# A change to a kernel

A Trainium2 kernel in Tile for eight cores. Each change is traced through the code before it is run; then its result is given, and at the end why.

## The inputs

From the reference program:

~~~python
kernel_name = 'mk_adj_resnorm_d2_adj_128_ea44a4'
_drawn_inputs = setup_float32
def setup_float32(seed: int = 0):
    np.random.seed(seed)
    _w = jnp.asarray
    def _rec_inputs():
        import jax
        import jax.numpy as jnp
        _gk = jax.random.key(0)
        x = -0.000929 + 1 * jax.random.normal(jax.random.fold_in(_gk, 1), (8192, 128), jnp.float32)
        _w = (1.0 + jnp.arange(8192, dtype=jnp.float32)) ** -0.5
        _w = _w / _w.mean()
        _pij = jnp.clip(0.000976562 * _w[:, None] * _w[None, :], 0.0, 1.0)
        _a = jax.random.uniform(jax.random.fold_in(_gk, 2), (8192, 8192)) < _pij
        _a = jnp.logical_or(_a, jnp.swapaxes(_a, -1, -2))
        _a = jnp.logical_or(_a, jnp.eye(8192, dtype=bool))
        _af = _a.astype(jnp.float32)
        _af = _af * jax.random.uniform(jax.random.fold_in(_gk, 3), (8192, 8192), jnp.float32, 0.05, 5.41998)
        adj = _af
        return x, adj
    x, adj = _rec_inputs()
    def _L0_gnn_setup():
        import jax, jax.numpy as jnp
        import numpy as np
        IN_F, OUT_F = (128, 128)
        R, LEV, N = (2, 2, 8192)
        JD = (R - 1) * LEV + 1
        key = jax.random.key(0)
        ks = jax.random.split(key, 7)
        x = jax.random.normal(ks[0], (N, IN_F), dtype=jnp.float32)
        d_list = jax.random.uniform(ks[1], (JD, N), dtype=jnp.float32)
        U = jax.random.normal(ks[2], (N, N), dtype=jnp.float32)
        Vt = jax.random.normal(ks[3], (N, N), dtype=jnp.float32)
        bound = float(np.sqrt(6.0 / (IN_F + OUT_F)))
        weight = jax.random.uniform(ks[4], (IN_F, OUT_F), dtype=jnp.float32, minval=-bound, maxval=bound)
        filt = jax.random.uniform(ks[5], (JD, N), dtype=jnp.float32, minval=0.9, maxval=1.1)
        bias = jnp.zeros((OUT_F,), dtype=jnp.float32)
        return {'x': x, 'd_list': d_list, 'U': U, 'Vt': Vt, 'weight': weight, 'filt': filt, 'bias': bias}
    _L0_gnn_all = _L0_gnn_setup()
    _L0_gnn_in = {k: v for k, v in _L0_gnn_all.items() if k in ('d_list', 'weight', 'filt', 'bias', )}
    del _L0_gnn_all
    def _L1_gnn_setup():
        import jax, jax.numpy as jnp
        import numpy as np
        N, E, D = (8192, 8192, 128)
        key = jax.random.key(0)
        k1, k2 = jax.random.split(key)
        X = jax.random.normal(k1, (N, D), dtype=jnp.float32)
        H = jax.random.uniform(k2, (N, E), dtype=jnp.float32)
        return {'X': X, 'H': H}
    _L1_gnn_all = _L1_gnn_setup()
    _L1_gnn_in = {k: v for k, v in _L1_gnn_all.items() if k in ()}
    del _L1_gnn_all
    return {
        "x": x,
        "adj": adj,
        "L0_gnn_d_list": _L0_gnn_in["d_list"],
        "L0_gnn_weight": _L0_gnn_in["weight"],
        "L0_gnn_filt": _L0_gnn_in["filt"],
        "L0_gnn_bias": _L0_gnn_in["bias"],
    }
def setup_float32(seed=0):
    import zlib
    import numpy as np
    out = dict(_drawn_inputs(seed))
    spreads = {'L0_gnn_bias': (0.0, 0.1)}
    factors = {}
    for name, (base, spread) in spreads.items():
        noise = np.random.default_rng([zlib.crc32(name.encode()), seed]).standard_normal(out[name].shape)
        drawn = base * np.exp(spread * noise) if base else spread * noise
        out[name] = jnp.asarray(drawn.astype(out[name].dtype))
    for name, factor in factors.items():
        out[name] = (out[name] * factor).astype(out[name].dtype)
    return out
def setup_inputs():
    return {k: jnp.asarray(v).astype(jnp.bfloat16) for k, v in setup_float32(0).items()}
~~~

## The kernel

This version passes the check below.

~~~python
import concourse.bass as bass
import concourse.tile as tile
from concourse import mybir
from concourse.replica_groups import get_cc_xor_peer_info
BF = mybir.dt.bfloat16
F32 = mybir.dt.float32
ALU = mybir.AluOpType
ACTF = mybir.ActivationFunctionType
GROUPS = [list(range(8))]
P = 128
KB = 1024
EPS = 1e-5
TINY = 2.938735877055719e-39
PEO = {mybir.EngineType.PE}
def input_shard_spec():
    ax = ("core_a", "core_b", "hbm")
    return {
        "L0_gnn_d_list": (None, ax),
        "L0_gnn_filt": (None, ax),
    }
def kernel(tc, ins, outs):
    nc = tc.nc
    x, adj = ins["x"], ins["adj"]
    dl, fl = ins["L0_gnn_d_list"], ins["L0_gnn_filt"]
    w, bias = ins["L0_gnn_weight"], ins["L0_gnn_bias"]
    out = outs[0]
    sync_dep = mybir.DependencyInfo(mybir.DependencyClass.Sync, mybir.DependencyReason.DATA)
    with (
        tc.sbuf_pool(name="big", bufs=1) as big,
        tc.sbuf_pool(name="small", bufs=1) as sm,
        tc.psum_pool(name="ps", bufs=1) as pp,
    ):
        at = [big.tile([P, 32, P, 2], BF, name=f"at{k}", offset=16 * KB * k) for k in range(8)]
        xt = big.tile([P, 32, 256], BF, name="xt", offset=128 * KB)
        NST = 5
        STG = 144 * KB
        z = [big.tile([P, 8, P], BF, name=f"z{k}", offset=164 * KB + 2 * KB * k) for k in range(8)]
        h = [big.tile([P, 4, 8, 130], BF, name=f"h{g}", offset=180 * KB + g * 8320) for g in range(2)]
        zl = [sm.tile([P, P], BF, name=f"zl{k}", tag="zl", bufs=2) for k in range(8)]
        hl = [sm.tile([P, 4, P], BF, name=f"hl{g}") for g in range(2)]
        yt = [sm.tile([P, P], BF, name=f"yt{k}") for k in range(2)]
        wt = sm.tile([P, P], BF, name="wt")
        ones = sm.tile([1, P], BF, name="ones")
        zeros = sm.tile([1, P], BF, name="zeros")
        sT = sm.tile([P, 8, 32], F32, name="sT")
        xb = sm.tile([P, 8, P], F32, name="xb")
        epst = sm.tile([P, 1], F32, name="epst")
        warm = sm.tile([P, 1], F32, name="warm")
        LATE = 112 * KB
        dd = big.tile([P, 3, 4, 64], BF, name="dd", offset=LATE)
        ff = big.tile([P, 3, 4, 64], BF, name="ff", offset=LATE + 1536)
        s3 = big.tile([P, 3, 256], F32, name="s3", offset=LATE + 3 * KB)
        s4 = big.tile([P, 256], F32, name="s4", offset=LATE + 6 * KB)
        bt = big.tile([1, P], BF, name="bt", offset=LATE + 7 * KB)
        bsb = big.tile([P, P], F32, name="bsb", offset=LATE + 8 * KB)
        xo = big.tile([P, 4, 256], BF, name="xo", offset=LATE + 9 * KB)
        xv = x[:, :].rearrange("(r m q e) f -> r q m (e f)", r=8, m=32, q=16, e=2)
        for r in range(8):
            nc.scalar.dma_start(out=xt[16 * r : 16 * r + 16, 0:16], in_=xv[r][:, 0:16])
        pid = nc.sync.partition_id()
        arow = adj[bass.ds(pid * 1024, 1024), :].rearrange("(c s q e) (d j) -> c e s d q j", c=4, s=4, q=32, e=2, d=4)
        acol = adj[:, bass.ds(pid * 1024, 1024)].rearrange("(r c p e) j -> c e p r j", r=8, c=4, p=P, e=2)
        ov = out[:, :].rearrange("(r c p e) f -> c p r (e f)", r=8, c=4, p=P, e=2)
        rows = []
        def throttle(d, q, n):
            if len(q) >= n:
                tc.add_manual_dep(d.ins, q[-n].ins.name, sync_dep, reason="throttle")
            q.append(d)
        def load_chunk(k):
            for c in range(4):
                n = 4 * k + c
                st = big.tile([P, 2048], BF, name=f"st{n}", offset=STG + 4 * KB * (n % NST))
                throttle(nc.sync.dma_start(out=st[:], in_=arow[k // 2, k % 2, c]), rows, 3)
                nc.vector.transpose(
                    at[k][:].rearrange("p m i e -> p m (i e)").bitcast(F32)[:, :, 32 * c : 32 * c + 32],
                    st[:].bitcast(F32).rearrange("p (a m q) -> p m a q", a=2, q=16),
                )
        nc.gpsimd.memset(epst[:], EPS)
        nc.gpsimd.memset(dd[:], 0.0)
        nc.gpsimd.memset(ff[:], 0.0)
        nc.gpsimd.memset(ones[:], 1.0)
        nc.gpsimd.memset(zeros[:], 0.0)
        for g in range(2):
            nc.gpsimd.memset(h[g][:, :, :, 128:130], 1.0)
        load_chunk(0)
        for r in range(8):
            nc.sync.dma_start(out=xt[16 * r : 16 * r + 16, 16:32], in_=xv[r][:, 16:32])
        for c in range(4):
            for t, src in ((dd, dl), (ff, fl)):
                nc.gpsimd.dma_start(out=t[32 * c : 32 * c + 1], in_=src[:, :].rearrange("l (k a j) -> a l k j", k=4, a=4)[c].unsqueeze(0))
        nc.gpsimd.dma_start(out=wt[:], in_=w[:, :])
        nc.gpsimd.dma_start(out=bt[:], in_=bias[:].unsqueeze(0))
        nc.vector.tensor_tensor(s3[:], dd[:].rearrange("p l k j -> p l (k j)"), ff[:].rearrange("p l k j -> p l (k j)"), ALU.mult)
        nc.vector.tensor_tensor(s3[:], s3[:], dd[:].rearrange("p l k j -> p l (k j)"), ALU.mult)
        nc.vector.tensor_tensor(s4[:], s3[:, 0, :], s3[:, 1, :], ALU.add)
        nc.vector.tensor_tensor(s4[:], s4[:], s3[:, 2, :], ALU.add)
        nc.vector.transpose(sT[:].rearrange("p (c e) q -> p c e q", e=2), s4[:].rearrange("p (c q e) -> p c e q", c=4, e=2))
        ps2 = [pp.tile([P, 4, P], F32, name=f"ps2_{g}") for g in range(2)]
        py2 = pp.tile([P, 2, 512], F32, name="py2", tag="py", bufs=1)
        def stage1(k):
            py = py2[:, k % 2, 0:P]
            for n in range(64):
                nc.tensor.matmul(py, xt[:, n // 2, 128 * (n % 2) : 128 * (n % 2) + 128], at[k][:, n // 2, :, n % 2], start=(n == 0), stop=(n == 63))
            nc.scalar.copy(yt[k % 2][:], py)
        def zmat(k, cc):
            pz = pp.tile([P, P], F32, name=f"pz{k}", tag="pz", bufs=1)
            nc.tensor.matmul(pz[:], yt[k % 2][:], wt[:], start=True, stop=True)
            nc.scalar.activation(zl[k][:], pz[:], ACTF.Copy, scale=sT[:, k, 0:1])
            cc.remote_dma_broadcast_einops(z[k][:], zl[k][:], remote_sem=cc.sems[k], repeat="R (a q) f -> S (R q) a f", sizes={"q": 16})
            cc.wait_inc(cc.sems[k], 16, acquire=[z[k][:]])
        def unit2(i, kz):
            for a in range(8):
                nc.tensor.matmul(
                    ps2[i // 4][:, i % 4, :],
                    at[i][:, 8 * (kz // 2) + a, :, kz % 2],
                    z[kz][:, a, :],
                    start=False,
                    stop=(kz == 7 and a == 7),
                    skip_group_check=True,
                )
        nc.scalar.activation(warm[:], epst[:], ACTF.Sqrt)
        with tc.collective(replica_groups=GROUPS, shared_outs=[t[:] for t in z], sems=8) as cc:
            pb = pp.tile([P, P], F32, name="pb", tag="pz", bufs=1)
            nc.tensor.matmul(pb[:], ones[:], bt[:], start=True, stop=True)
            nc.scalar.copy(bsb[:], pb[:])
            for k in range(1, 7):
                load_chunk(k)
                if k == 2:
                    nc.sync.dma_start(out=xo[:], in_=x[bass.ds(pid * 1024, 1024), :].rearrange("(c p e) f -> p c (e f)", c=4, e=2))
                    nc.gpsimd.tensor_tensor(xb[:], xo[:].rearrange("p c (e f) -> p (c e) f", e=2), bsb[:].unsqueeze(1).to_broadcast([P, 8, P]), ALU.add)
            load_chunk(7)
            with tc.manual_schedule(engines=PEO):
                for g in range(2):
                    nc.tensor.matmul(ps2[g][:].rearrange("p a b -> p (a b)"), zeros[:], zeros[:, 0:1].to_broadcast([1, 512]), start=True, stop=False, skip_group_check=True)
                todo = []
                budget = {1: 2, 2: 4, 3: 5, 4: 5, 5: 5, 6: 5, 7: 2}
                for k in range(8):
                    stage1(k)
                    todo += [(i, k - 1) for i in range(k)] if k else []
                    todo += [(k, j) for j in range(k)]
                    nb = budget.get(k, 0)
                    todo.sort(key=lambda t: (t[0] // 4, t[1], t[0]))
                    for u in todo[: nb // 2]:
                        unit2(*u)
                    zmat(k, cc)
                    for u in todo[nb // 2 : nb]:
                        unit2(*u)
                    todo = todo[nb:]
                n0 = sum(1 for u in todo if u[0] < 4) + 10
                todo = todo[:n0] + [(i, 7) for i in range(4)] + todo[n0:] + [(i, 7) for i in range(4, 8)]
                for u in todo:
                    unit2(*u)
        soff = [144 * KB, 128 * KB] + [16 * KB * k for k in range(6)]
        slab = {}
        def load_slab(k, r0, nr, c0, nc_, off):
            t = big.tile([P, nr, nc_], BF, name=f"slab{k}_{r0}_{c0}", offset=off)
            throttle(nc.sync.dma_start(out=t[:], in_=acol[k // 2, k % 2][:, r0 : r0 + nr, c0 : c0 + nc_]), rows, 3)
            for r in range(nr):
                for blk in range(c0 // 128, (c0 + nc_) // 128):
                    cl = 256 * (blk // 2) - c0 + blk % 2
                    slab[k, r0 + r, blk] = t[:, r, cl : cl + 255 : 2]
        for k in range(6):
            for r in (4, 6, 0, 2) if k == 0 else (0, 2, 4, 6):
                load_slab(k, r, 2, 0, 1024, soff[k] + 2 * KB * r)
        for b in range(2):
            for k in (6, 7):
                for r in (0, 4):
                    load_slab(k, r, 4, 512 * b, 512, soff[k] + 8 * KB * b + KB * r)
        t1 = [big.tile([P, 4, P], F32, name=f"t1_{g}", offset=160 * KB + 2 * KB * g) for g in range(2)]
        h32 = [big.tile([P, 4, P], F32, name=f"h32_{g}", offset=LATE + 2 * KB * g) for g in range(2)]
        def ln(t, n, dst, nm):
            st6 = sm.tile([P, n, 6], F32, name=f"st6{nm}")
            mv = sm.tile([P, n, 2], F32, name=f"mv{nm}")
            rs = sm.tile([P, n], F32, name=f"rs{nm}")
            for q in range(n):
                nc.vector.bn_stats(st6[:, q, :], t[:, q, :])
            for q in range(n):
                nc.vector.bn_aggr(mv[:, q, :], st6[:, q, :])
            nc.scalar.activation(rs[:], mv[:, :, 1], ACTF.Sqrt, bias=epst[:, 0:1])
            nc.vector.reciprocal(rs[:], rs[:])
            for q in range(n):
                nc.vector.tensor_scalar(dst(q), t[:, q, :], mv[:, q, 0:1], rs[:, q : q + 1], ALU.subtract, ALU.mult)
            return mv, rs
        with tc.collective(replica_groups=GROUPS, shared_outs=[t[:, :, :, 0:128] for t in h], sems=2) as cc:
            for g in range(2):
                nc.vector.tensor_tensor(t1[g][:], ps2[g][:], xb[:, 4 * g : 4 * g + 4, :], ALU.add)
                mv, rs = ln(t1[g], 4, lambda q: hl[g][:, q, :], f"a{g}")
                cc.remote_dma_broadcast_einops(h[g][:, :, :, 0:128], hl[g][:], remote_sem=cc.sems[g], repeat="R p k f -> S p k R f")
                cc.wait_inc(cc.sems[g], 16, acquire=[h[g][:]])
                for q in range(4):
                    nc.gpsimd.tensor_scalar(h32[g][:, q, :], t1[g][:, q, :], mv[:, q, 0:1], rs[:, q : q + 1], ALU.subtract, ALU.mult)
        y = [big.tile([P, 4, P], F32, name=f"y{b}", offset=LATE + 8 * KB + 2 * KB * b) for b in range(2)]
        ob = [big.tile([P, 2, P], BF, name=f"ob{g}", offset=LATE + 12 * KB + 512 * g) for g in range(4)]
        og = [big.tile([P, 8, 256], BF, name=f"og{g}", offset=96 * KB + 4 * KB * g) for g in range(4)]
        with tc.collective(replica_groups=GROUPS, shared_outs=[t[:] for t in og], sems=4) as cc:
            def gather(g):
                for arm in tc.SwitchCoreId([mybir.EngineType.Pool]):
                    rank = arm.logical % 8
                    to = get_cc_xor_peer_info(arm.logical, rank, node_id_4=arm.node_id_4)
                    cc.remote_dma(
                        og[g][:, rank],
                        ob[g][:].rearrange("p a f -> p (a f)"),
                        remote_sem=cc.sems[g],
                        pid=to.peer_pid,
                        routing_id=to.peer_routing_id,
                        dma_engine_mask=to.peer_dma_mask,
                    )
                    if rank == 0:
                        n = sum(get_cc_xor_peer_info(arm.logical + r, r, node_id_4=arm.node_id_4).peer_dma_mask.bit_count() for r in range(8))
                        cc.wait_inc(cc.sems[g], n, acquire=[og[g][:]])
                nc.sync.dma_start(out=ov[g], in_=og[g][:], cond=pid == 0)
            with tc.manual_schedule(engines=PEO):
                ps3 = [pp.tile([P, 2, 512], F32, name=f"ps3_{b}", tag=("ps3", "py")[b], bufs=1) for b in range(2)]
                for g in range(4):
                    nc.tensor.matmul(ps3[g // 2][:, g % 2, 0:258], zeros[:], zeros[:, 0:1].to_broadcast([1, 258]), start=True, stop=False, skip_group_check=True)
                def kt3(k, r, blks):
                    for blk in blks:
                        nc.tensor.matmul(
                            ps3[blk // 4][:, blk // 2 % 2, 129 * (blk % 2) : 129 * (blk % 2) + 129],
                            slab[k, r, blk],
                            h[k // 4][:, k % 4, r, 0:129],
                            start=False,
                            stop=(k == 7 and r == 7),
                            skip_group_check=True,
                        )
                for k in range(6):
                    for r in range(8):
                        kt3(k, r, range(8))
                for b in range(2):
                    for k in (6, 7):
                        for r in range(8):
                            kt3(k, r, range(4 * b, 4 * b + 4))
            for b in range(2):
                pv = ps3[b][:, :, 0:258].rearrange("p g (e f) -> p g e f", e=2)
                deg = pv[:, :, :, 128]
                m = sm.tile([P, 2, 2], F32, name=f"m{b}")
                inv = sm.tile([P, 2, 2], F32, name=f"inv{b}")
                nc.vector.tensor_scalar(m[:], deg, TINY, None, ALU.is_le)
                nc.vector.scalar_tensor_tensor(m[:], deg, -TINY, m[:], ALU.is_ge, ALU.mult)
                nc.vector.tensor_tensor(inv[:], deg, m[:], ALU.add)
                nc.vector.reciprocal(inv[:], inv[:])
                nc.vector.scalar_tensor_tensor(inv[:], m[:], 0.0, inv[:], ALU.is_equal, ALU.mult)
                st6 = sm.tile([P, 4, 6], F32, name=f"st6y{b}")
                mv = sm.tile([P, 4, 2], F32, name=f"mvy{b}")
                rs = sm.tile([P, 4], F32, name=f"rsy{b}")
                nm = sm.tile([P, 2], F32, name=f"nmy{b}")
                for g in range(2):
                    two = slice(2 * g, 2 * g + 2)
                    for q in range(2):
                        nc.vector.scalar_tensor_tensor(y[b][:, 2 * g + q, :], pv[:, g, q, 0:128], inv[:, g, q : q + 1], h32[b][:, 2 * g + q, :], ALU.mult, ALU.add)
                    for q in range(2 * g, 2 * g + 2):
                        nc.vector.bn_stats(st6[:, q, :], y[b][:, q, :])
                    for q in range(2 * g, 2 * g + 2):
                        nc.vector.bn_aggr(mv[:, q, :], st6[:, q, :])
                    nc.scalar.activation(rs[:, two], mv[:, two, 1], ACTF.Sqrt, bias=epst[:, 0:1])
                    nc.vector.reciprocal(rs[:, two], rs[:, two])
                    if g == 0:
                        nc.vector.scalar_tensor_tensor(nm[:], mv[:, two, 0], -1.0, rs[:, two], ALU.mult, ALU.mult)
                    for q in range(2):
                        if g == 0:
                            nc.scalar.activation(ob[2 * b][:, q, :], y[b][:, q, :], ACTF.Identity, scale=rs[:, q : q + 1], bias=nm[:, q : q + 1])
                        else:
                            nc.vector.tensor_scalar(ob[2 * b + 1][:, q, :], y[b][:, 2 + q, :], mv[:, 2 + q, 0:1], rs[:, 2 + q : 3 + q], ALU.subtract, ALU.mult)
                    gather(2 * b + g)
~~~

## The check

Each version is built for the chip and then run in the instruction-level simulator with its race detector on. The run must end, and the outputs must be finite and agree with the reference within bounds. A version can fail by a data race, a semaphore race, a deadlock, NaN or inf, wrong values, a read of memory that it has not written, or a refusal by the build. The simulator fills memory that was never written with NaN and refuses most reads of bytes that still belong to an earlier tile. Tile gives a tile its slot at its first write; tiles of one tag take their slots in the order in which the code first writes them, while other ready work may be reordered; a deadlock over slots is found when the kernel is built. The race detector takes semaphore waits and drains, with what follows from them, as order. Queue order serves between TensorE's matmuls and transposes, except in the row-tile case below; on another engine it does not order a compute instruction's write after an earlier compute instruction's read, whatever the distance. It also counts as data races, when nothing orders them, two engines on one PSUM bank and 32-partition quadrant, reads included; two matmuls from different row tiles of one tiling mode into one bank and quadrant; and two Pool instructions in which different Q7 cores both read or both write the same 16 partitions, the cores being counted from each operand's start partition. A wait on an engine's compute instruction covers its earlier compute instructions. Most reads of SBUF or PSUM bytes last written under another tensor's name are refused, padding included.

## Change 1, to the kernel above

~~~diff
--- before.py
+++ after.py
@@ -1,3 +1,4 @@
+import contextlib
 import concourse.bass as bass
 import concourse.tile as tile
 from concourse import mybir
@@ -97,15 +98,19 @@
         nc.vector.transpose(sT[:].rearrange("p (c e) q -> p c e q", e=2), s4[:].rearrange("p (c q e) -> p c e q", c=4, e=2))
         ps2 = [pp.tile([P, 4, P], F32, name=f"ps2_{g}") for g in range(2)]
         py2 = pp.tile([P, 2, 512], F32, name="py2", tag="py", bufs=1)
+        wps = pp.tile([P, 512], F32, name="wps", tag="pz", bufs=1)
+        wsb = big.tile([P, P], BF, name="wsb", offset=LATE + 14 * KB)
+        nc.gpsimd.memset(wsb[:], 0.0)
         def stage1(k):
             py = py2[:, k % 2, 0:P]
             for n in range(64):
                 nc.tensor.matmul(py, xt[:, n // 2, 128 * (n % 2) : 128 * (n % 2) + 128], at[k][:, n // 2, :, n % 2], start=(n == 0), stop=(n == 63))
             nc.scalar.copy(yt[k % 2][:], py)
+        last_zl = [None]
         def zmat(k, cc):
             pz = pp.tile([P, P], F32, name=f"pz{k}", tag="pz", bufs=1)
             nc.tensor.matmul(pz[:], yt[k % 2][:], wt[:], start=True, stop=True)
-            nc.scalar.activation(zl[k][:], pz[:], ACTF.Copy, scale=sT[:, k, 0:1])
+            last_zl[0] = nc.scalar.activation(zl[k][:], pz[:], ACTF.Copy, scale=sT[:, k, 0:1])
             cc.remote_dma_broadcast_einops(z[k][:], zl[k][:], remote_sem=cc.sems[k], repeat="R (a q) f -> S (R q) a f", sizes={"q": 16})
             cc.wait_inc(cc.sems[k], 16, acquire=[z[k][:]])
         def unit2(i, kz):
@@ -119,42 +124,49 @@
                     skip_group_check=True,
                 )
         nc.scalar.activation(warm[:], epst[:], ACTF.Sqrt)
+        order = contextlib.ExitStack()
+        order.enter_context(tc.manual_schedule(engines=PEO))
         with tc.collective(replica_groups=GROUPS, shared_outs=[t[:] for t in z], sems=8) as cc:
-            pb = pp.tile([P, P], F32, name="pb", tag="pz", bufs=1)
-            nc.tensor.matmul(pb[:], ones[:], bt[:], start=True, stop=True)
-            nc.scalar.copy(bsb[:], pb[:])
             for k in range(1, 7):
                 load_chunk(k)
                 if k == 2:
                     nc.sync.dma_start(out=xo[:], in_=x[bass.ds(pid * 1024, 1024), :].rearrange("(c p e) f -> p c (e f)", c=4, e=2))
+            load_chunk(7)
+            for g in range(2):
+                nc.tensor.matmul(ps2[g][:].rearrange("p a b -> p (a b)"), zeros[:], zeros[:, 0:1].to_broadcast([1, 512]), start=True, stop=False, skip_group_check=True)
+            for i in range(20):
+                nc.tensor.matmul(wps[:], wsb[:], at[0][:, 0:16, 0:32, 0], start=True, stop=True)
+            todo = []
+            budget = {1: 2, 2: 4, 3: 5, 4: 5, 5: 5, 6: 5, 7: 2}
+            for k in range(8):
+                stage1(k)
+                todo += [(i, k - 1) for i in range(k)] if k else []
+                todo += [(k, j) for j in range(k)]
+                nb = budget.get(k, 0)
+                todo.sort(key=lambda t: (t[0] // 4, t[1], t[0]))
+                for u in todo[: min(1, nb)]:
+                    unit2(*u)
+                zmat(k, cc)
+                if k == 3:
+                    pb = pp.tile([P, P], F32, name="pb", tag="pz", bufs=1)
+                    nc.tensor.matmul(pb[:], ones[:], bt[:], start=True, stop=True)
+                    nc.scalar.copy(bsb[:], pb[:])
                     nc.gpsimd.tensor_tensor(xb[:], xo[:].rearrange("p c (e f) -> p (c e) f", e=2), bsb[:].unsqueeze(1).to_broadcast([P, 8, P]), ALU.add)
-            load_chunk(7)
-            with tc.manual_schedule(engines=PEO):
-                for g in range(2):
-                    nc.tensor.matmul(ps2[g][:].rearrange("p a b -> p (a b)"), zeros[:], zeros[:, 0:1].to_broadcast([1, 512]), start=True, stop=False, skip_group_check=True)
-                todo = []
-                budget = {1: 2, 2: 4, 3: 5, 4: 5, 5: 5, 6: 5, 7: 2}
-                for k in range(8):
-                    stage1(k)
-                    todo += [(i, k - 1) for i in range(k)] if k else []
-                    todo += [(k, j) for j in range(k)]
-                    nb = budget.get(k, 0)
-                    todo.sort(key=lambda t: (t[0] // 4, t[1], t[0]))
-                    for u in todo[: nb // 2]:
-                        unit2(*u)
-                    zmat(k, cc)
-                    for u in todo[nb // 2 : nb]:
-                        unit2(*u)
-                    todo = todo[nb:]
-                n0 = sum(1 for u in todo if u[0] < 4) + 10
-                todo = todo[:n0] + [(i, 7) for i in range(4)] + todo[n0:] + [(i, 7) for i in range(4, 8)]
-                for u in todo:
+                for u in todo[1:nb]:
                     unit2(*u)
+                todo = todo[nb:]
+            n0 = sum(1 for u in todo if u[0] < 4) + 4
+            todo = todo[:n0] + [(i, 7) for i in range(4)] + todo[n0:] + [(i, 7) for i in range(4, 8)]
+            for u in todo:
+                unit2(*u)
         soff = [144 * KB, 128 * KB] + [16 * KB * k for k in range(6)]
         slab = {}
         def load_slab(k, r0, nr, c0, nc_, off):
             t = big.tile([P, nr, nc_], BF, name=f"slab{k}_{r0}_{c0}", offset=off)
-            throttle(nc.sync.dma_start(out=t[:], in_=acol[k // 2, k % 2][:, r0 : r0 + nr, c0 : c0 + nc_]), rows, 3)
+            d = nc.sync.dma_start(out=t[:], in_=acol[k // 2, k % 2][:, r0 : r0 + nr, c0 : c0 + nc_])
+            if k == 1 and r0 > 0:
+                tc.add_manual_dep(d.ins, last_zl[0].ins.name, sync_dep, reason="let the last z go first")
+            throttle(d, rows, 3)
             for r in range(nr):
                 for blk in range(c0 // 128, (c0 + nc_) // 128):
                     cl = 256 * (blk // 2) - c0 + blk % 2
@@ -162,10 +174,9 @@
         for k in range(6):
             for r in (4, 6, 0, 2) if k == 0 else (0, 2, 4, 6):
                 load_slab(k, r, 2, 0, 1024, soff[k] + 2 * KB * r)
-        for b in range(2):
+        for g in range(4):
             for k in (6, 7):
-                for r in (0, 4):
-                    load_slab(k, r, 4, 512 * b, 512, soff[k] + 8 * KB * b + KB * r)
+                load_slab(k, 0, 8, 256 * g, 256, soff[k] + 4 * KB * g)
         t1 = [big.tile([P, 4, P], F32, name=f"t1_{g}", offset=160 * KB + 2 * KB * g) for g in range(2)]
         h32 = [big.tile([P, 4, P], F32, name=f"h32_{g}", offset=LATE + 2 * KB * g) for g in range(2)]
         def ln(t, n, dst, nm):
@@ -189,7 +200,7 @@
                 cc.wait_inc(cc.sems[g], 16, acquire=[h[g][:]])
                 for q in range(4):
                     nc.gpsimd.tensor_scalar(h32[g][:, q, :], t1[g][:, q, :], mv[:, q, 0:1], rs[:, q : q + 1], ALU.subtract, ALU.mult)
-        y = [big.tile([P, 4, P], F32, name=f"y{b}", offset=LATE + 8 * KB + 2 * KB * b) for b in range(2)]
+        y = [big.tile([P, 2, P], F32, name=f"y{g}", offset=LATE + 8 * KB + KB * g) for g in range(4)]
         ob = [big.tile([P, 2, P], BF, name=f"ob{g}", offset=LATE + 12 * KB + 512 * g) for g in range(4)]
         og = [big.tile([P, 8, 256], BF, name=f"og{g}", offset=96 * KB + 4 * KB * g) for g in range(4)]
         with tc.collective(replica_groups=GROUPS, shared_outs=[t[:] for t in og], sems=4) as cc:
@@ -209,56 +220,47 @@
                         n = sum(get_cc_xor_peer_info(arm.logical + r, r, node_id_4=arm.node_id_4).peer_dma_mask.bit_count() for r in range(8))
                         cc.wait_inc(cc.sems[g], n, acquire=[og[g][:]])
                 nc.sync.dma_start(out=ov[g], in_=og[g][:], cond=pid == 0)
-            with tc.manual_schedule(engines=PEO):
-                ps3 = [pp.tile([P, 2, 512], F32, name=f"ps3_{b}", tag=("ps3", "py")[b], bufs=1) for b in range(2)]
-                for g in range(4):
-                    nc.tensor.matmul(ps3[g // 2][:, g % 2, 0:258], zeros[:], zeros[:, 0:1].to_broadcast([1, 258]), start=True, stop=False, skip_group_check=True)
-                def kt3(k, r, blks):
-                    for blk in blks:
-                        nc.tensor.matmul(
-                            ps3[blk // 4][:, blk // 2 % 2, 129 * (blk % 2) : 129 * (blk % 2) + 129],
-                            slab[k, r, blk],
-                            h[k // 4][:, k % 4, r, 0:129],
-                            start=False,
-                            stop=(k == 7 and r == 7),
-                            skip_group_check=True,
-                        )
-                for k in range(6):
+            ps3 = [pp.tile([P, 2, 129], F32, name=f"ps3_{g}", tag=("py" if g == 3 else f"ps3_{g}"), bufs=1) for g in range(4)]
+            for g in range(4):
+                nc.tensor.matmul(ps3[g][:].rearrange("p a b -> p (a b)"), zeros[:], zeros[:, 0:1].to_broadcast([1, 258]), start=True, stop=False, skip_group_check=True)
+            def kt3(k, r, blks):
+                for blk in blks:
+                    nc.tensor.matmul(
+                        ps3[blk // 2][:, blk % 2, :],
+                        slab[k, r, blk],
+                        h[k // 4][:, k % 4, r, 0:129],
+                        start=False,
+                        stop=(k == 7 and r == 7),
+                        skip_group_check=True,
+                    )
+            for k in range(6):
+                for r in range(8):
+                    kt3(k, r, range(8))
+            for g in range(4):
+                for k in (6, 7):
                     for r in range(8):
-                        kt3(k, r, range(8))
-                for b in range(2):
-                    for k in (6, 7):
-                        for r in range(8):
-                            kt3(k, r, range(4 * b, 4 * b + 4))
-            for b in range(2):
-                pv = ps3[b][:, :, 0:258].rearrange("p g (e f) -> p g e f", e=2)
-                deg = pv[:, :, :, 128]
-                m = sm.tile([P, 2, 2], F32, name=f"m{b}")
-                inv = sm.tile([P, 2, 2], F32, name=f"inv{b}")
+                        kt3(k, r, (2 * g, 2 * g + 1))
+            for g in range(4):
+                deg = ps3[g][:, :, 128]
+                m = sm.tile([P, 2], F32, name=f"m{g}")
+                inv = sm.tile([P, 2], F32, name=f"inv{g}")
                 nc.vector.tensor_scalar(m[:], deg, TINY, None, ALU.is_le)
                 nc.vector.scalar_tensor_tensor(m[:], deg, -TINY, m[:], ALU.is_ge, ALU.mult)
                 nc.vector.tensor_tensor(inv[:], deg, m[:], ALU.add)
                 nc.vector.reciprocal(inv[:], inv[:])
                 nc.vector.scalar_tensor_tensor(inv[:], m[:], 0.0, inv[:], ALU.is_equal, ALU.mult)
-                st6 = sm.tile([P, 4, 6], F32, name=f"st6y{b}")
-                mv = sm.tile([P, 4, 2], F32, name=f"mvy{b}")
-                rs = sm.tile([P, 4], F32, name=f"rsy{b}")
-                nm = sm.tile([P, 2], F32, name=f"nmy{b}")
-                for g in range(2):
-                    two = slice(2 * g, 2 * g + 2)
-                    for q in range(2):
-                        nc.vector.scalar_tensor_tensor(y[b][:, 2 * g + q, :], pv[:, g, q, 0:128], inv[:, g, q : q + 1], h32[b][:, 2 * g + q, :], ALU.mult, ALU.add)
-                    for q in range(2 * g, 2 * g + 2):
-                        nc.vector.bn_stats(st6[:, q, :], y[b][:, q, :])
-                    for q in range(2 * g, 2 * g + 2):
-                        nc.vector.bn_aggr(mv[:, q, :], st6[:, q, :])
-                    nc.scalar.activation(rs[:, two], mv[:, two, 1], ACTF.Sqrt, bias=epst[:, 0:1])
-                    nc.vector.reciprocal(rs[:, two], rs[:, two])
-                    if g == 0:
-                        nc.vector.scalar_tensor_tensor(nm[:], mv[:, two, 0], -1.0, rs[:, two], ALU.mult, ALU.mult)
-                    for q in range(2):
-                        if g == 0:
-                            nc.scalar.activation(ob[2 * b][:, q, :], y[b][:, q, :], ACTF.Identity, scale=rs[:, q : q + 1], bias=nm[:, q : q + 1])
-                        else:
-                            nc.vector.tensor_scalar(ob[2 * b + 1][:, q, :], y[b][:, 2 + q, :], mv[:, 2 + q, 0:1], rs[:, 2 + q : 3 + q], ALU.subtract, ALU.mult)
-                    gather(2 * b + g)
+                st6 = sm.tile([P, 2, 6], F32, name=f"st6y{g}")
+                mv = sm.tile([P, 2, 2], F32, name=f"mvy{g}")
+                rs = sm.tile([P, 2], F32, name=f"rsy{g}")
+                nm = sm.tile([P, 1], F32, name=f"nmy{g}")
+                for q in range(2):
+                    nc.vector.scalar_tensor_tensor(y[g][:, q, :], ps3[g][:, q, 0:128], inv[:, q : q + 1], h32[g // 2][:, 2 * (g % 2) + q, :], ALU.mult, ALU.add)
+                    nc.vector.bn_stats(st6[:, q, :], y[g][:, q, :])
+                    nc.vector.bn_aggr(mv[:, q, :], st6[:, q, :])
+                nc.scalar.activation(rs[:], mv[:, :, 1], ACTF.Sqrt, bias=epst[:, 0:1])
+                nc.vector.reciprocal(rs[:], rs[:])
+                nc.vector.scalar_tensor_tensor(nm[:], mv[:, 0, 0:1], -1.0, rs[:, 0:1], ALU.mult, ALU.mult)
+                nc.scalar.activation(ob[g][:, 0, :], y[g][:, 0, :], ACTF.Identity, scale=rs[:, 0:1], bias=nm[:])
+                nc.vector.tensor_scalar(ob[g][:, 1, :], y[g][:, 1, :], mv[:, 1, 0:1], rs[:, 1:2], ALU.subtract, ALU.mult)
+                gather(g)
+        order.close()
~~~

### Trace

1. The diff, in order.
 - `import contextlib`.
 - `wps` [P,512] F32 joins PSUM tag "pz". `wsb` [P,P] BF sits at LATE+14 KiB and is zeroed on Pool.
 - `last_zl` keeps the newest zl activation.
 - `manual_schedule(engines=PEO)` now opens before the first collective and closes at `order.close()`.
 - The pb/bsb/xb block moves from before `load_chunk(7)` to after `zmat(3)`.
 - Twenty warm-up matmuls go into `wps`. One unit precedes `zmat`, and `n0` ends in +4.
 - slab1 DMAs with r0>0 get a dependency on the last zl. Slabs 6 and 7 are cut in four by columns.
 - `y` and `ps3` become four tiles each, `ps3[3]` on tag "py". The tail is rewritten per g.

2. PSUM. ps2_0 and ps2_1 take 2 banks, "py" takes 2 (py2 is 4 KiB), "pz" takes 1 (`wps` is 512·4 = 2048 B). Then ps3_0, ps3_1 and ps3_2 take one each, at 2·129·4 = 1032 B padded. The total is 8 of 8. `ps3[3]` takes py2's slot after the copy to `yt[1]` for k=7, which precedes it on every path. The 258-column opening matmul stays in one bank. It fits, with nothing over.

3. Tag "pz" order. The writes run wps, pz0, pz1, pz2, pz3, pb, pz4 to pz7, and PE is held to program order. Each is freed by its scalar reader, and `wps` by its own matmuls. Can pb block pz4? pb is freed by `nc.scalar.copy(bsb[:], pb[:])`, so the question moves to whether bsb can get bytes (step 5).

4. Warm-up operands. `at[0][:, 0:16, 0:32, 0]` is 16·32 = 512 columns. Chunk 0's c=0 transpose writes F32 columns 0:32 of every m, which is i = 0..31 with both e, so these bytes are written. `wsb` is written by its memset under its own name, and 126..126.25 KiB is clear of `xo` (121..123 KiB). Zero times finite is finite, and nothing reads `wps`.

5. The LATE region. at[7] covers 112..128 KiB, and its first write, in `load_chunk(7)`, now comes in code before the reads of `wsb`, `bt` and `xo` and before the first write of `bsb`. Is a read taken from bytes already overwritten, or is there a slot cycle? A slot is given at first write, so at[7] needs dd, ff, s3, s4, bt, wsb and xo all released. xo is written by a DMA traced before chunk 3 and released only by the xb add. That add reads bsb, so at[7] cannot take its bytes before bsb has been written and read.
 Can bsb take its bytes? Nothing live holds 120..120.5 KiB while at[7] waits, and the two have different tags, so no tag order puts at[7] first. The chain is warm-ups, stage1(0..3), pb, bsb, xb, release, at[7], stage1(7). None of stage1(0..6) reads at[7]. The chain has no cycle.

6. Queues behind the waiting transposes. DVE holds nothing that stage1(0..6) needs once chunks 0..6 are transposed. On sync, st28 to st31 use slots 3, 4, 0, 1, freed by chunks 5 and 6 (n = 23..26). Slab0 r=4 lies at 152 KiB, slot 2, last used by n=27; the other slab0 loads wait for chunk 7, which does not need them. On Pool, xb follows `zmat(3)`'s broadcast and `wait_inc`. Every core sends z0..z6 without at[7], so a wait for any of these ends. zl7 itself depends on xb through at[7].

7. Unit order. k=0: nb=0, and `todo[1:0]` is empty. k=1: todo is (0,0),(1,0); (0,0) runs before zmat(1), (1,0) after, and both need only z0. k=4: one unit, then zmat(4), then four more; every kz is at most 3. Before zmat(k) only z up to k-1 is required, so cores cannot wait in a ring. At the end the sort puts group 0 first, so n0 = all group-0 units plus 4, then (0..3,7), the remainder, then (4..7,7). Each pair appears once.

8. The new dependency. `load_slab` runs after all `zmat` calls, so `last_zl[0]` is zl7's activation. zl7 needs pz7 and zl5's slot, neither of which needs a slab. Slab1 lies over `xt`, which stage1(7) must release anyway. The throttled loads behind it merely start later.

9. Slabs 6 and 7. Size 8·256·2 = 4 KiB, at soff + 4 KiB·g; g=3 ends exactly at 16 KiB. For blk = 2g+e, `cl = 256*g - 256*g + e = e`, so slices 0:255:2 and 1:256:2 give 128 columns each. Keys [6..7, 0..7, 0..7] are all filled before `kt3` looks them up.

10. Stage 3. blk writes `ps3[blk // 2][:, blk % 2, :]`, 129 columns in a bank opened with start=True; later matmuls add with start=False. For g=0 the reader starts after k=7, r=7 on blocks 0,1, while PE goes on in ps3_1's bank. The Trainium skill's PSUM page reports collisions only within one bank and quadrant; the four tiles have separate banks. DVE and ACT share no PSUM bank in this tail: ACT reads `y` from SBUF.

11. Tail operands. `deg` is [P,2] strided by 129 and is the only PSUM tensor input of each instruction, as the skill's PSUM page requires. `h32[g // 2][:, 2 * (g % 2) + q]` selects h32[1] row 3 for g=3, q=1, the old index. `nm` is [P,1], written before the Identity that uses it. `ob[g]` now has ACT writing row 0 and DVE row 1; both are tracked writes before `gather(g)` reads the tile. y[3] ends at LATE+12 KiB, where ob[0] begins.

12. Space in bytes. `big` ends at 184320 + 16640 = 200960. The fixed small tiles come to 8960, plus epst and warm (64 when padded to 32), plus the ln set 2·160 = 320. The tail set was 2·256 = 512 and is now 4·224 = 896. The sum is 211200 against about 212,800: room remains.

13. Scope of the manual order. It now spans three collectives and `gather`'s Pool switch, but names only PE. The contexts nest properly, and PE program order is what steps 5 and 7 follow. Whether the builder objects to that scope is not printed.

14. Weighing. No value or index error was found. The riskiest access is at[7] over the live bt, xo, wsb and bsb; it is closed by xo's release through the `nc.gpsimd.tensor_tensor(xb[:], ...)` that reads bsb. If this fails, a slot deadlock there at build is likeliest. The forecast is a pass.

Verdict before the run: it passes the check (chance of passing: 73 in 100).

### Result

The version deadlocked.

~~~text
concourse.bass_interp.DeadlockException: Deadlock detected!
Tile at7_110 (needed by I-287, InstStreamTranspose from kernel.py::75) is waiting for a slot of tag 'offset=114688 bytes=16384 bufs=1 align_bytes=32' of pool 'big' (bufs=1); live tiles on the bytes of that tag's free slots: xo_147.
Tile pz4_764 (needed by I-765, InstMatmult from kernel.py::112) is waiting for a slot of tag 'pz' of pool 'ps' (bufs=1); all of that tag's slots are held by pb_655.
Tile slab0_6_0_1397 (needed by I-1398, InstDMACopy from kernel.py::166) is waiting for a slot of tag 'offset=159744 bytes=4096 bufs=1 align_bytes=32' of pool 'big' (bufs=1); all of that tag's slots are held by st28_285.
If the tiles on a line above must be live at the same time, raise bufs= for their tag or give some of them another tag.
If tiles on the same bytes must be live at the same time, give one of them other bytes, for example with offset= or a larger ring window.
Core 0, ins I-657, InstTensorCopy from kernel.py::153 deadlocked waiting for instruction I-287, InstStreamTranspose from kernel.py::75 to start in instruction I-657
Core 0, ins I-658, InstTensorTensor from kernel.py::154 deadlocked waiting for instruction I-657, InstTensorCopy from kernel.py::153 to complete in instruction I-658
Core 0, ins I-766, InstActivation from kernel.py::113 deadlocked waiting for instruction I-765, InstMatmult from kernel.py::112 to complete in instruction I-766
Core 0, ins I-767, InstRemoteDMABroadcastHostgenTriggerAnt from kernel.py::114 deadlocked waiting for instruction I-766, InstActivation from kernel.py::113 to complete in instruction I-767
Core 0, ins I-768, InstRemoteWaitInc from kernel.py::115 deadlocked waiting for instruction I-767, InstRemoteDMABroadcastHostgenTriggerAnt from kernel.py::114 to complete in instruction I-768
Core 0, ins I-769, InstMatmult from kernel.py::118 deadlocked waiting for instruction I-765, InstMatmult from kernel.py::112 to start in instruction I-769
[cut]
~~~

## Trying a fix

`Tile at7_110` cannot start at I-287 because `xo_147` is live on its bytes. `xo` is freed by the `xb` add, I-658, which needs the `bsb` copy, I-657; I-657 waits for I-287 to start. Overlapping offset tiles keep the program order of their first writes, whatever their tags, so step 5's argument from different tags fails. The change moved the pb/bsb/xb block behind `load_chunk(7)`: `bsb` at 120 KiB now follows `at[7]` at 112..128 KiB. `pz4_764` behind `pb_655`, and `slab0_6_0_1397` behind `st28_285`, follow from it. The message is cut. A repair must put the first write of `bsb` and the last read of `xo` before `at[7]` in code. Moving `load_chunk(7)` behind the add keeps the bias matmul after `zmat(3)`. No other printed tile has this inverted order.

~~~diff
--- before.py
+++ after.py
@@ -132,5 +132,4 @@
                 if k == 2:
                     nc.sync.dma_start(out=xo[:], in_=x[bass.ds(pid * 1024, 1024), :].rearrange("(c p e) f -> p c (e f)", c=4, e=2))
-            load_chunk(7)
             for g in range(2):
                 nc.tensor.matmul(ps2[g][:].rearrange("p a b -> p (a b)"), zeros[:], zeros[:, 0:1].to_broadcast([1, 512]), start=True, stop=False, skip_group_check=True)
@@ -153,4 +152,5 @@
                     nc.scalar.copy(bsb[:], pb[:])
                     nc.gpsimd.tensor_tensor(xb[:], xo[:].rearrange("p c (e f) -> p (c e) f", e=2), bsb[:].unsqueeze(1).to_broadcast([P, 8, P]), ALU.add)
+                    load_chunk(7)
                 for u in todo[1:nb]:
                     unit2(*u)
~~~

In code, `bsb` is now written and read before `at[7]`, so the chain runs from `stage1(3)` through `bsb`, `xb` and `at[7]` to `stage1(7)` without a return. `load_chunk(7)` still precedes `stage1(7)` and every slab, and the staging and throttle order stays. No bytes are added. The remaining risk is a second fault that the deadlock hid, in the wide PE order or the rewritten tail; a pass is likelier. Chance of passing: 83 in 100.

The patched version passed the check.

The run confirms the cycle and shows no second fault behind it; the patched version was not run on a chip. The patch cures the fault for the check and keeps the bias block behind `zmat(3)`. It gives up only the place of chunk 7's loads and transposes before the stage loop. The sentence that a repair must put the first write of `bsb` and the last read of `xo` before `at[7]` in code is too strong: `bsb` on free bytes outside `at[7]` would also break the cycle.

## Why change 1 failed

The deciding rule comes from how Tile treats tiles placed by offset: where their bytes overlap, first writes keep program order, and each waits for the last use of the tiles written earlier there, even a use that stands later in code. The check's sentence on tiles of one tag is a different rule. Before the change, `bsb` was written and the `xb` add stood in code before `load_chunk(7)`, which protected these lines.

On a chip. The build stops while the instructions are being ordered, so no program exists and nothing reaches a chip.

The trace in hindsight. Step 5 went wrong. It found the right bytes and the link from `at[7]` through `xo` and the `xb` add to `bsb`, then closed with "the two have different tags, so no tag order puts at[7] first". That confined first-write order to one tag. The layout was printed: `bsb` at `LATE + 8 * KB` lies within `at[7]`'s 16 KiB, and the diff put its first write after `load_chunk(7)`. Asking whether `bsb` must follow `at[7]` on those bytes would have closed the cycle.

Step 3 passed the "pz" question to step 5 and inherits its error: pb does block pz4. Step 6's "Every core sends z0..z6 without at[7]" is false, since pz4 waits for pb; of these, z4 to z6 cannot go out. Its conclusion that a wait for any of z0..z6 ends falls with it. The `wait_inc` it puts ahead of `xb` does not hold `xb` in any case: by default it only declares the count, and later reads and writes of the acquired buffer wait for it. Step 14 did name this place as the riskiest, but relied on the `xb` add, which could never run. In the patched version `load_chunk(7)` follows that add, so the chain that step 5 described does hold there.

To carry over. When a change moves a tile's first write past that of another tile on overlapping bytes, check, tags differing or not, whether the earlier tile in code needs bytes whose release depends on the later one.
